# Attention stage: depth of the row-maximum lookahead, the cost model that spreads its entries over the main steps, and the set-up of the ones rows

A Trainium2 kernel in raw Bass, reviewed for correctness before it was run.

## The reference

~~~python
import numpy as np
import jax
import jax.numpy as jnp
def _softmax(x, axis=-1):
    return jax.nn.softmax(x, axis=axis)
def _gelu(x):
    return jax.nn.gelu(x, approximate=True)
def _silu(x):
    return jax.nn.silu(x)
def _sigmoid(x):
    return jax.nn.sigmoid(x)
def _layernorm(x, axis=-1, eps=1e-05):
    m = jnp.mean(x, axis=axis, keepdims=True)
    v = jnp.var(x, axis=axis, keepdims=True)
    return (x - m) / jnp.sqrt(v + eps)
def _scatter_add(tgt, idx, src, axis=0):
    return tgt.at[idx].add(src)
def _segment_sum(src, seg, n):
    return jax.ops.segment_sum(src, seg, n)
kernel_name = 'mk_prb_d1_jaxref_r2_cb913a'
def setup_inputs(seed: int=0):
    np.random.seed(seed)
    _w = jnp.asarray
    def _L0_attn_setup():
        import jax, jax.numpy as jnp
        import numpy as np
        D_EMB = 512
        D_ATTN = 512
        NUM_HEADS = 16
        HEAD_DIM = D_ATTN // NUM_HEADS
        SEQ = 1024
        BS = 2
        key = jax.random.key(seed)
        ks = jax.random.split(key, 6)
        s = 1.0 / np.sqrt(D_EMB)
        return {'x': jax.random.normal(ks[0], (BS, SEQ, D_EMB), dtype=jnp.float32), 'W_q': jax.random.uniform(ks[1], (D_ATTN, D_EMB), jnp.float32, -s, s), 'W_k': jax.random.uniform(ks[2], (D_ATTN, D_EMB), jnp.float32, -s, s), 'W_v': jax.random.uniform(ks[3], (D_ATTN, D_EMB), jnp.float32, -s, s), 'W_o': jax.random.uniform(ks[4], (D_ATTN, D_ATTN), jnp.float32, -s, s), 'b_o': jax.random.uniform(ks[5], (D_ATTN,), jnp.float32, -s, s)}
    _L0_attn_in = _L0_attn_setup()
    def _L0_ffn_setup():
        import jax, jax.numpy as jnp
        import numpy as np
        DIM = 512
        def _reference_tuple_inner(x, W_r, W_k, W_v, mu_r, mu_k):
            B, T, C = x.shape
            x_prev = jnp.concatenate([jnp.zeros((B, 1, C), x.dtype), x[:, :-1, :]], axis=1)
            xr = mu_r * x + (1.0 - mu_r) * x_prev
            xk = mu_k * x + (1.0 - mu_k) * x_prev
            r = jax.nn.sigmoid(jnp.einsum('btc,dc->btd', xr, W_r))
            k = jnp.einsum('btc,dc->btd', xk, W_k)
            k_act = jnp.square(jax.nn.relu(k))
            out = r * jnp.einsum('btc,dc->btd', k_act, W_v)
            new_state = x[:, -1, :]
            return (out, new_state)
        key = jax.random.key(seed)
        ks = jax.random.split(key, 6)
        B, T, C = (8, 1024, DIM)
        x = jax.random.normal(ks[0], (B, T, C), dtype=jnp.float32)
        s = 1.0 / np.sqrt(C)
        W_r = jax.random.uniform(ks[1], (C, C), jnp.float32, -s, s)
        W_k = jax.random.uniform(ks[2], (C, C), jnp.float32, -s, s)
        W_v = jax.random.uniform(ks[3], (C, C), jnp.float32, -s, s)
        mu_r = jax.random.uniform(ks[4], (C,), jnp.float32)
        mu_k = jax.random.uniform(ks[5], (C,), jnp.float32)
        return {'x': x, 'W_r': W_r, 'W_k': W_k, 'W_v': W_v, 'mu_r': mu_r, 'mu_k': mu_k}
    _L0_ffn_in = _L0_ffn_setup()
    _d = {'L0_attn_x': _L0_attn_in['x'], 'L0_attn_W_q': _L0_attn_in['W_q'], 'L0_attn_W_k': _L0_attn_in['W_k'], 'L0_attn_W_v': _L0_attn_in['W_v'], 'L0_attn_W_o': _L0_attn_in['W_o'], 'L0_attn_b_o': _L0_attn_in['b_o'], 'L0_ffn_W_r': _L0_ffn_in['W_r'], 'L0_ffn_W_k': _L0_ffn_in['W_k'], 'L0_ffn_W_v': _L0_ffn_in['W_v'], 'L0_ffn_mu_r': _L0_ffn_in['mu_r'], 'L0_ffn_mu_k': _L0_ffn_in['mu_k']}
    _x0 = _d['L0_attn_x']
    _d['L0_attn_x'] = jax.random.normal(jax.random.fold_in(jax.random.key(seed), 1), (4, 2048, 512), dtype=_x0.dtype)
    del _x0
    return _d
def reference(L0_attn_x, L0_attn_W_q, L0_attn_W_k, L0_attn_W_v, L0_attn_W_o, L0_attn_b_o, L0_ffn_W_r, L0_ffn_W_k, L0_ffn_W_v, L0_ffn_mu_r, L0_ffn_mu_k):
    def _L0_attn_ref(x, W_q, W_k, W_v, W_o, b_o):
        import jax, jax.numpy as jnp
        import numpy as np
        D_EMB = 512
        D_ATTN = 512
        NUM_HEADS = 16
        HEAD_DIM = D_ATTN // NUM_HEADS
        SEQ = 1024
        BS = 2
        bs, seq_len, _ = x.shape
        q = jnp.einsum('bse,ae->bsa', x, W_q).reshape(bs, seq_len, NUM_HEADS, HEAD_DIM)
        k = jnp.einsum('bse,ae->bsa', x, W_k).reshape(bs, seq_len, NUM_HEADS, HEAD_DIM)
        v = jnp.einsum('bse,ae->bsa', x, W_v).reshape(bs, seq_len, NUM_HEADS, HEAD_DIM)
        q = q.transpose(0, 2, 1, 3)
        k = k.transpose(0, 2, 1, 3)
        v = v.transpose(0, 2, 1, 3)
        scores = jnp.einsum('bhqd,bhkd->bhqk', q, k)
        causal = jnp.tril(jnp.ones((seq_len, seq_len), dtype=bool))
        scores = jnp.where(causal, scores, -jnp.inf)
        attn = jax.nn.softmax(scores / np.sqrt(HEAD_DIM), axis=-1)
        ctx = jnp.einsum('bhqk,bhkd->bhqd', attn, v)
        ctx = ctx.transpose(0, 2, 1, 3).reshape(bs, seq_len, D_ATTN)
        return jnp.einsum('bsa,oa->bso', ctx, W_o) + b_o
    def _L0_ffn_ref(x, W_r, W_k, W_v, mu_r, mu_k):
        import jax, jax.numpy as jnp
        import numpy as np
        DIM = 512
        def _reference_tuple_inner(x, W_r, W_k, W_v, mu_r, mu_k):
            B, T, C = x.shape
            x_prev = jnp.concatenate([jnp.zeros((B, 1, C), x.dtype), x[:, :-1, :]], axis=1)
            xr = mu_r * x + (1.0 - mu_r) * x_prev
            xk = mu_k * x + (1.0 - mu_k) * x_prev
            r = jax.nn.sigmoid(jnp.einsum('btc,dc->btd', xr, W_r))
            k = jnp.einsum('btc,dc->btd', xk, W_k)
            k_act = jnp.square(jax.nn.relu(k))
            out = r * jnp.einsum('btc,dc->btd', k_act, W_v)
            new_state = x[:, -1, :]
            return (out, new_state)
        return _reference_tuple_inner(x, W_r, W_k, W_v, mu_r, mu_k)[0]
    x = L0_attn_x
    xn = _layernorm(x, axis=-1)
    x = x + _L0_attn_ref(xn, L0_attn_W_q, L0_attn_W_k, L0_attn_W_v, L0_attn_W_o, L0_attn_b_o) + _L0_ffn_ref(xn, L0_ffn_W_r, L0_ffn_W_k, L0_ffn_W_v, L0_ffn_mu_r, L0_ffn_mu_k)
    return x
_drawn_inputs = setup_inputs
def setup_inputs(seed=0):
    import zlib
    import numpy as np
    out = dict(_drawn_inputs(seed))
    spreads = {}
    factors = {'L0_attn_W_q': 6.755, 'L0_attn_W_k': 6.449, 'L0_ffn_W_r': 3.158, 'L0_ffn_mu_r': 6.455}
    for name, (base, spread) in spreads.items():
        noise = np.random.default_rng([zlib.crc32(name.encode()), seed]).standard_normal(out[name].shape)
        drawn = base * np.exp(spread * noise) if base else spread * noise
        out[name] = jnp.asarray(drawn.astype(out[name].dtype))
    for name, factor in factors.items():
        out[name] = (out[name] * factor).astype(out[name].dtype)
    return out
~~~

## The kernel before

This version passed the check below.

Parts that the change does not touch are left out, as marked.

~~~python
from contextlib import ExitStack
import concourse.bass as bass
from concourse import mybir
F32 = mybir.dt.float32
F32R = mybir.dt.float32r
BF16 = mybir.dt.bfloat16
ALU = mybir.AluOpType
ACT = mybir.ActivationFunctionType
AX_X = mybir.AxisListType.X
P = 128
B, T, D = 4, 2048, 512
H, HD = 16, 32
HG = P // HD
G = H // HG
BLK = 512
NB = T // BLK
ET = D // P
TT = BLK // P
QK_ROWS = 3 * HD
SCALE = float(HD) ** -0.5
EPS = 1e-5
MASKED = -1e30
FIRST = 1
DMA_FIRST = 16
# ... lines 25 to 29 left out
def project_and_ffn(nc, x, w_t, b_o, mu_r, mu_k, q_hi, q_lo, k_hi, k_lo, v_all, part):
    NT = 2 * G + 4 * TT
    RING = 6
    Q0, K0, V0, R0, C0, F0 = 0, G, 2 * G, 2 * G + TT, 2 * G + 2 * TT, 2 * G + 3 * TT
    NS = 4
    with ExitStack() as ctx:
        def sb(name, shape, dt=F32):
            return ctx.enter_context(nc.sbuf_tensor(name, shape, dt))
        def sem(name):
            return ctx.enter_context(nc.semaphore(name))
# ... lines 40 to 63 left out
        ring = [ctx.enter_context(nc.psum_tensor(f"ring{s}", [P, BLK], F32)) for s in range(RING)]
        tps = [ctx.enter_context(nc.psum_tensor(f"tps{s}", [P, BLK], F32)) for s in range(2)]
# ... lines 66 to 103 left out
        LAST_READER = [(qk_done, Q0, 2 * G), (v_done, V0, TT), (tanh_done, R0, TT), (relu_done, C0, TT),
                       (f_done, F0, TT)]
        def wait_ring(eng, n0, m):
            i, blk = n0
            prev = blk * NT + m - RING
            for done, first, count in LAST_READER:
                if prev < 0:
                    eng.wait_ge(done, i * (NB * count) + FIRST)
                elif first <= prev % NT < first + count:
                    eng.wait_ge(done, i * (NB * count) + prev // NT * count + prev % NT - first + 1 + FIRST)
        with nc.Block() as block:
            @block.sync
            def _(sp):
# ... lines 117 to 128 left out
                with sp.Fori(0, B) as i:
                    for blk in range(NB):
                        for m in range(2 * G):
                            c = blk * 2 * G + m
                            g = m % G
                            hi, lo = (q_hi, q_lo) if m < K0 else (k_hi, k_lo)
                            rows = bass.ds(i * (G * P) + g * P, P)
                            sp.wait_ge(qk_done, i * (NB * 2 * G) + c + 1 + FIRST)
# ... lines 137 to 151 left out
                        nxt = blk + 2
                        row = i * T + nxt * BLK if nxt < NB else ((i + 1) % B) * T + (nxt - NB) * BLK
                        sp.dma_start(xb[blk % 2][:], x[bass.ds(row, BLK), :].rearrange("(t p) d -> p t d", p=P)
                                     ).then_inc(x_ld[blk % 2], 16)
# ... lines 156 to 162 left out
            @block.gpsimd
            def _(pool):
                nc.gpsimd.memset(ident[:], 1.0).then_inc(ones_set, 1)
                pool.wait_ge(ones_set, 1)
                nc.gpsimd.affine_select(out=ident[:], in_=ident[:], compare_op=ALU.is_equal, fill=0.0, base=0,
                                        pattern=[[-1, P]], channel_multiplier=1).then_inc(ident_set, 1)
                pool.wait_ge(small_ld, 48)
                def residual(buf, n):
                    pool.wait_ge(xn_done, n)
                    for t in range(TT):
                        nc.gpsimd.tensor_tensor(buf[:, t, :], buf[:, t, :], bias[:], ALU.add).then_inc(res_done, 1)
                residual(xb[0], TT)
                with pool.Fori(0, B) as i:
                    for blk in range(NB):
                        n = i * NB + blk
                        residual(xb[(blk + 1) % 2], (n + 2) * TT)
                        for t in range(TT):
                            c = blk * TT + t
                            pool.wait_ge(f_done, i * (NB * TT) + c + 1 + FIRST)
                            pool.wait_ge(res_done, (n + 1) * TT)
                            nc.gpsimd.tensor_tensor(f_out[c % 2][:], f_out[c % 2][:], xb[blk % 2][:, t, :],
                                                    ALU.add).then_inc(part_done, 1)
            @block.scalar
            def _(act):
# ... lines 187 to 208 left out
                with act.Fori(0, B) as i:
                    for blk in range(NB):
# ... lines 211 to 239 left out
                        for t in range(TT):
                            act.wait_ge(tile_done, tile0 + C0 + t + 1)
                            if t >= 2:
                                act.wait_ge(clo_done, n * TT + t - 1 + FIRST)
                            else:
                                act.wait_ge(clo_done, n * TT + FIRST)
                            nc.scalar.activation(relu[t % 2][:], ring[(blk * NT + C0 + t) % RING][:], ACT.Relu)\
# ... lines 247 to 252 left out
            def _(dve):
# ... lines 254 to 287 left out
                with dve.Fori(0, B) as i:
                    for blk in range(NB):
# ... lines 290 to 322 left out
                        if blk < NB - 1:
                            nc.vector.tensor_copy(xf[:, :, 0:1], xf[:, :, BLK:BLK + 1]).then_inc(col_zero, 1)
                        else:
                            nc.vector.memset(xf[:, :, 0:1], 0.0).then_inc(col_zero, 1)
                        s = (blk + 1) % 2
                        moments(xb[s], s, i * 32 + (16 if s else 32) + 16 * ((blk - (1 - s)) // 2 if s else (blk - 1) // 2), n + 1)
                        split_tile(6)
                        split_tile(7)
# ... lines 331 to 358 left out
                        for t in range(TT):
                            c = blk * TT + t
                            dve.wait_ge(tile_done, tile0 + F0 + t + 1)
                            dve.wait_ge(part_stored[c % 2], i * (NB * TT // 2 * 16) + 16 * (c // 2) + DMA_FIRST)
                            nc.vector.tensor_tensor(f_out[c % 2][:], ring[(blk * NT + F0 + t) % RING][:],
                                                    gate[:, t, :], ALU.mult).then_inc(f_done, 1)
            @block.tensor
            def _(pe):
                def transposes(n, first=False):
                    pe.wait_ge(xn_done, (n + 1) * TT)
                    for e in range(ET):
                        if e >= 2:
                            pe.wait_ge(xf_done, n * ET + e - 1)
                        elif e == 0 and not first:
                            pe.wait_ge(xf_done, n * ET)
                        for t in range(TT):
                            last = nc.tensor.transpose(tps[e % 2][:, t * P:(t + 1) * P], xn[:, t, e * P:(e + 1) * P],
                                                       ident[:])
                        last.then_inc(t_done, 1)
                def product(n0, m, pairs, operand=None):
                    wait_ring(pe, n0, m)
                    out = ring[(n0[1] * NT + m) % RING]
                    for k, (lhs, rhs) in enumerate(pairs):
                        if operand and k % 3 == 0:
                            pe.wait_ge(operand[0], operand[1] + k // 3 + 1)
                        last = nc.tensor.matmul(out[:], lhs, rhs, start=(k == 0), stop=(k == len(pairs) - 1))
                    last.then_inc(tile_done, 1)
                def channels_out(a, w, cols):
                    return [(wx[:, e, cols], ax[:, e, :]) for e in range(ET)
                            for wx, ax in ((w_hi[w], a[0]), (w_hi[w], a[1]), (w_lo[w], a[0]))]
                def tokens_out(a, w, cols):
                    return [(ax[:, e, cols], wx[:, e, :]) for e in range(ET)
                            for ax, wx in ((a[0], w_hi[w]), (a[0], w_lo[w]), (a[1], w_hi[w]))]
                a, b = (a_hi, a_lo), (b_hi, b_lo)
                tile = [slice(t * P, (t + 1) * P) for t in range(4)]
                pe.wait_ge(ident_set, 1)
                transposes(0, first=True)
                pe.wait_ge(w_split, 6)
                with pe.Fori(0, B) as i:
                    for blk in range(NB):
                        n = i * NB + blk
                        n0 = (i, blk)
                        for g in range(G):
                            product(n0, Q0 + g, channels_out(a, 0, tile[g]), (xlo_done, n * ET) if g == 0 else None)
                        for g in range(G):
                            product(n0, K0 + g, channels_out(a, 1, tile[g]))
                        for t in range(TT):
                            product(n0, V0 + t, tokens_out(a, 2, tile[t]))
                        pe.wait_ge(mlo_done, n * 2 + 1 + FIRST)
                        for t in range(TT):
                            product(n0, R0 + t, tokens_out(b, 3, tile[t]))
                        pe.wait_ge(mlo_done, n * 2 + 2 + FIRST)
                        for t in range(TT):
                            product(n0, C0 + t, channels_out(a, 4, tile[t]))
                        transposes(n + 1)
                        for t in range(TT):
                            product(n0, F0 + t, tokens_out(b, 5, tile[t]),
                                    (clo_done, n * TT + FIRST) if t == 0 else None)
def attention(nc, q_hi, q_lo, k_hi, k_lo, v_all, ctx_t):
    NG = B * G
    KT = T // P
    STEPS = [TT * (j + 1) for j in range(NB)]
    S0 = [sum(STEPS[:j]) for j in range(NB)]
    NSTEP = sum(STEPS)
    NPAIR = NSTEP // 2
    NPR = 4
    NX = 3
    ENTRY = []
    for j in range(NB):
        chunks = [(j, h, r, c) for h in range(HG) for r in range(TT) for c in range(j + 1)]
        ENTRY += chunks[:2 * NX] + ([(j - 1,)] if j else []) + chunks[2 * NX:]
    ENTRY.append((NB - 1,))
    NENT = len(ENTRY)
    TAKEN = [sum(len(x) > 1 for x in ENTRY[:e + 1]) for e in range(NENT)]
    NTAKE = TAKEN[-1]
    AHEAD = 76
    ROWS_AHEAD = sum(len(x) == 1 for x in ENTRY[:AHEAD])
    def share_out():
        pieces = []
        for n in range(NSTEP):
            j = max(j for j in range(NB) if S0[j] <= n)
            r = n - S0[j] - j * TT
            w = BLK - max(r, 0) * P
            qk = max(w, 2 * P) + (P if r >= 0 else 0)
            pieces += [qk, qk, 4 * w, qk, qk, 4 * w if n % 2 else 0]
        cost = [0 if len(x) == 1 else 140 + (BLK if x[3] < x[0] else (x[2] + 1) * P)
                for x in ENTRY[AHEAD:] + ENTRY[:AHEAD]]
        out, done, spent = [], 0, 0
        for x in pieces:
            spent += x
            until = done
            while until < NENT and sum(cost[:until + 1]) * sum(pieces) <= spent * sum(cost):
                until += 1
            out.append((AHEAD + done, AHEAD + until))
            done = until
        out[-1] = (out[-1][0], AHEAD + NENT)
        return out
    SHARE = share_out()
    NPIECE = len(SHARE) // NSTEP
    def step(x):
        over, n = divmod(x, NSTEP)
        j = max(j for j in range(NB) if S0[j] <= n)
        return over, j, n - S0[j], n
    def unit_ended(x, last):
        over, j, kt, n = step(x)
        return over * NB + j if x >= 0 and kt == STEPS[j] - 1 and not (last and over == 2) else None
    PEEL = 6
    NPAIRS = NG // 2
    PAIR = 2 * NSTEP
    def entries_of(x, last):
        over, j, kt, n = step(x)
        pieces = [[(over + p // NENT, p % NENT) for p in range(*SHARE[n * NPIECE + k])] for k in range(NPIECE)]
        return [[x for x in piece if not (last and x[0] >= 2)] for piece in pieces]
    def bank(place, period):
        return place % period % NX
    def bank_before(place, period):
        at = place % period
        return place - NX if at >= NX else place - at - 1 - (period - 1 - at) % NX
    with ExitStack() as ctx:
        def sb(name, shape, dt=F32):
            return ctx.enter_context(nc.sbuf_tensor(name, shape, dt))
        def sem(name):
            return ctx.enter_context(nc.semaphore(name))
        qs = [sb(f"q_stack{s}", [P, HG, T], F32R) for s in range(2)]
        ks = [sb(f"k_stack{s}", [P, HG, T], F32R) for s in range(2)]
        vs = [sb(f"v_group{s}", [P, KT, P]) for s in range(2)]
        pr = [sb(f"probs{s}", [P, HG, BLK]) for s in range(NPR)]
        o_sb = [sb(f"o_sb{s}", [P, BLK]) for s in range(2)]
        s_sb = [sb(f"s_sb{s}", [P, BLK]) for s in range(2)]
        o_n = [sb(f"o_norm{s}", [P, BLK]) for s in range(2)]
        tri = sb("tri", [P, BLK])
        junk = [sb(f"junk{s}", [P, BLK]) for s in range(NX)]
        m_part = sb("m_part", [P, HG * TT, NB])
        m_neg = [sb(f"m_neg{s}", [P, HG * TT]) for s in range(2)]
        m_row = [sb(f"m_row{s}", [HG * TT, P], F32R) for s in range(2)]
        ident = sb("ident2", [P, P])
        ident_b = sb("ident_b", [P, P], BF16)
        tri_b = sb("tri_b", [P, P], BF16)
        ones = sb("ones", [P, HD])
        sT = [ctx.enter_context(nc.psum_tensor(f"scores_t{h}", [P, BLK], F32)) for h in range(NX)]
        mx = [ctx.enter_context(nc.psum_tensor(f"scores{s}", [P, BLK], F32)) for s in range(NX)]
        o_ps = ctx.enter_context(nc.psum_tensor("o_ps", [P, BLK], F32))
        s_ps = ctx.enter_context(nc.psum_tensor("s_ps", [P, BLK], F32))
        q_ld = [[sem(f"q_loaded{s}{j}") for j in range(NB)] for s in range(2)]
        kv_ld = [[sem(f"kv_loaded{s}{j}") for j in range(NB)] for s in range(2)]
        m_ld = [sem(f"m_loaded{j}") for j in range(NB)]
        o_st = [sem(f"o_stored{s}") for s in range(2)]
        cst0 = sem("const_base")
        cst = sem("const_ready")
        one_rows = sem("one_rows_ready")
        mm_done = sem("chunk_done")
        mx_freed = sem("chunk_taken")
        neg_done = sem("m_neg_ready")
        row_done = sem("m_row_ready")
        qk_done = sem("scores_t_done")
        ex_done = sem("probs_done")
        pv_done = sem("pv_done")
        pair_done = sem("pair_added")
        sm_done = sem("sum_done")
        o_cp = sem("o_copied")
        s_cp = sem("s_copied")
        rc_done = sem("recip_done")
        on_done = sem("o_norm_done")
        with nc.Block() as block:
            def load_q(sp, g, par, j):
                src = [a[bass.ds(g * P, P), j * BLK:(j + 1) * BLK].rearrange("(h d) t -> d h t", h=HG)
                       for a in (q_hi, q_hi, q_lo)]
# ... lines 526 to 530 left out
                       for a in (k_hi, k_lo, k_hi)]
                for c in range(3):
                    sp.dma_start(ks[par][c * HD:(c + 1) * HD, :, j * BLK:(j + 1) * BLK].bitcast(F32), src[c]
                                 ).then_inc(kv_ld[par][j], 16)
                sp.dma_start(vs[par][:, j * TT:(j + 1) * TT, :],
                             v_all[bass.ds(g * T + j * BLK, BLK), :].rearrange("(t p) c -> p t c", p=P)
                             ).then_inc(kv_ld[par][j], 16)
            def store_m(sp, mg, par, j):
                u = j % 2
                sp.wait_ge(row_done, mg * NB + j + 1)
                for h in range(HG):
                    sp.dma_start(qs[par][QK_ROWS:QK_ROWS + 1, h, j * BLK:(j + 1) * BLK].bitcast(F32),
                                 m_row[u][h * TT:(h + 1) * TT, :].bitcast(F32)).then_inc(m_ld[j], 16)
            @block.sync
            def _(sp):
                start_counters(sp, [on_done], o_st)
                for j in range(NB):
                    load_kv(sp, 0, 0, j)
                    load_q(sp, 0, 0, j)
                for j in range(NB):
                    load_kv(sp, 1, 1, j)
                    load_q(sp, 1, 1, j)
                for j in range(ROWS_AHEAD):
                    store_m(sp, 0, 0, j)
                def store_o(g0, u):
                    par, j = divmod(u, NB)
                    sp.wait_ge(on_done, g0 * NB + u + 1 + FIRST)
                    sp.dma_start(ctx_t[bass.ds((g0 + par) * P, P), j * BLK:(j + 1) * BLK], o_n[u % 2][:]
                                 ).then_inc(o_st[u % 2], 16)
                def body(g0, last):
                    for par in range(2):
                        g = g0 + par
                        for j in range(NB):
                            u = par * NB + j
                            if not last:
                                if j == NB - 1:
                                    for c in range(NB - 1):
                                        sp.wait_ge(pv_done, g * NSTEP + S0[j] + (c + 1) * TT)
                                        load_kv(sp, g + 2, par, c)
                            if u >= 1:
                                store_o(g0, u - 1)
                            if j < NB - ROWS_AHEAD:
                                store_m(sp, g, par, ROWS_AHEAD + j)
                            elif not (last and par == 1):
                                store_m(sp, g + 1, 1 - par, j - (NB - ROWS_AHEAD))
                            if not last:
                                sp.wait_ge(qk_done, g * (NSTEP * HG) + (S0[j] + STEPS[j]) * HG)
                                load_q(sp, g + 2, par, j)
                        if not last:
                            sp.wait_ge(pv_done, (g + 1) * NSTEP)
                            load_kv(sp, g + 2, par, NB - 1)
                    store_o(g0, 2 * NB - 1)
                with sp.Fori(0, NPAIRS - 1) as i:
                    body(2 * i, False)
                body(NG - 2, True)
                for s in range(2):
                    sp.wait_ge(o_st[s], NG * NB // 2 * 16 + DMA_FIRST)
            @block.gpsimd
            def _(pool):
                nc.gpsimd.memset(ones[:], 1.0).then_inc(cst, 1)
                nc.gpsimd.memset(ident[:], 1.0).then_inc(cst0, 1)
                nc.gpsimd.memset(tri[:], 0.0).then_inc(cst0, 1)
                nc.gpsimd.memset(ident_b[:], 1.0).then_inc(cst0, 1)
                nc.gpsimd.memset(tri_b[:], 0.0).then_inc(cst0, 1)
                pool.wait_ge(cst0, 4)
                nc.gpsimd.affine_select(out=ident_b[:], in_=ident_b[:], compare_op=ALU.is_equal, fill=0.0, base=0,
                                        pattern=[[-1, P]], channel_multiplier=1).then_inc(cst, 1)
                nc.gpsimd.affine_select(out=tri_b[:], in_=tri_b[:], compare_op=ALU.is_ge, fill=MASKED, base=0,
                                        pattern=[[1, P]], channel_multiplier=-1).then_inc(cst, 1)
                nc.gpsimd.affine_select(out=ident[:], in_=ident[:], compare_op=ALU.is_equal, fill=0.0, base=0,
                                        pattern=[[-1, P]], channel_multiplier=1).then_inc(cst, 1)
                nc.gpsimd.affine_select(out=tri[:, BLK - P:BLK], in_=tri[:, BLK - P:BLK], compare_op=ALU.is_ge,
                                        fill=MASKED, base=0, pattern=[[-1, P]], channel_multiplier=1).then_inc(cst, 1)
                pool.wait_ge(cst, 5)
                for s in range(2):
                    pool.wait_ge(one_rows, s)
                    nc.gpsimd.memset(ks[s][QK_ROWS:QK_ROWS + 1, :, :].bitcast(F32), 1.0).then_inc(one_rows, 1)
                pool.wait_ge(one_rows, 2)
                def at(g0, x, last):
                    over, j, kt, n = step(x)
                    g = g0 + over
                    if n % 2 == 1 and not (last and over == 2):
                        col = max(kt - j * TT, 0) * P
                        pool.wait_ge(ex_done, (g * NSTEP + n + 1) * HG)
                        pool.wait_ge(pv_done, g * NSTEP + n)
                        even, odd = pr[(x - 1) % NPR], pr[x % NPR]
                        nc.gpsimd.tensor_tensor(even[:, :, col:], even[:, :, col:], odd[:, :, col:], ALU.add)\
                            .then_inc(pair_done, 1)
                    u = unit_ended(x - 6, last)
                    if u is not None:
                        pool.wait_ge(rc_done, (g0 * NB + u + 1) * TT)
                        pool.wait_ge(o_st[u % 2], (g0 * NB + u - u % 2) * 8 + DMA_FIRST)
                        nc.gpsimd.tensor_tensor(o_n[u % 2][:], o_sb[u % 2][:], s_sb[u % 2][:], ALU.mult)\
                            .then_inc(on_done, 1)
                for x in range(PEEL):
                    at(0, x, False)
                with pool.Fori(0, NPAIRS - 1) as i:
                    for x in range(PEEL, PAIR + PEEL):
                        at(2 * i, x, False)
                for x in range(PEEL, PAIR + PEEL):
                    at(NG - 2, x, True)
            @block.scalar
            def _(act):
                def at(g0, x, last):
                    over, j, kt, n = step(x)
                    g = g0 + over
                    if not (last and over == 2):
                        col = max(kt - j * TT, 0) * P
                        if x >= NPR:
                            act.wait_ge(sm_done, g0 * NPAIR + (x - NPR) // 2 + 1)
                        for h in range(HG):
                            act.wait_ge(qk_done, (g * NSTEP + n) * HG + h + 1)
                            nc.scalar.activation(pr[x % NPR][:, h, col:], sT[bank(x * HG + h, PAIR * HG)][:, col:],
                                                 ACT.Exp, scale=SCALE).then_inc(ex_done, 1)
                    u = unit_ended(x - 1, last)
                    if u is not None:
                        act.wait_ge(on_done, g0 * NB + max(u - 1, 0) + FIRST)
                        act.wait_ge(pv_done, g0 * NSTEP + x)
                        nc.scalar.activation(o_sb[u % 2][:], o_ps[:], ACT.Copy).then_inc(o_cp, 1)
                    u = unit_ended(x - 2, last)
                    if u is not None:
                        act.wait_ge(sm_done, g0 * NPAIR + (x - 1) // 2)
                        nc.scalar.activation(s_sb[u % 2][:], s_ps[:], ACT.Copy).then_inc(s_cp, 1)
                for x in range(PEEL):
                    at(0, x, False)
                with act.Fori(0, NPAIRS - 1) as i:
                    for x in range(PEEL, PAIR + PEEL):
                        at(2 * i, x, False)
                for x in range(PEEL, PAIR + PEEL):
                    at(NG - 2, x, True)
            @block.vector
            def _(dve):
                dve.wait_ge(cst, 5)
                def take(mg0, over, e, first=False):
                    mg = mg0 + over
                    s = bank(over * NENT + e - AHEAD, 2 * NENT)
                    dve.wait_ge(mm_done, mg * NENT + e + 1)
                    if len(ENTRY[e]) == 1:
                        j, = ENTRY[e]
                        if j >= 2:
                            dve.wait_ge(m_ld[j - 2], (mg + 1) * (HG * 16))
                        elif not first:
                            dve.wait_ge(m_ld[j + 2], mg * (HG * 16))
                        nc.vector.tensor_copy(m_row[j % 2][:], mx[s][0:HG * TT, 0:P]).then_inc(row_done, 1)
                        return
                    j, h, r, c = ENTRY[e]
                    if (h, r, c) == (0, 0, 0) and not (first and j == 0):
                        dve.wait_ge(neg_done, mg * NB + j)
                    dst = m_part[:, h * TT + r, c:c + 1]
                    if c < j:
                        nc.vector.tensor_reduce(dst, mx[s][:], AX_X, ALU.max).then_inc(mx_freed, 1)
                    else:
                        w = (r + 1) * P
                        dve.nop(nofuse=True)
                        nc.vector.tensor_tensor_reduce(
                            out=junk[s][:, 0:w], in0=mx[s][:, 0:w], in1=tri[:, BLK - w:BLK], scale=1.0,
                            scalar=MASKED, op0=ALU.add, op1=ALU.max, accum_out=dst).then_inc(mx_freed, 1)
                    if (h, r, c) == (HG - 1, TT - 1, j):
                        dve.wait_ge(mx_freed, mg * NTAKE + TAKEN[e])
                        nc.vector.tensor_reduce(m_neg[j % 2][:], m_part[:, :, 0:j + 1], AX_X, ALU.max,
                                                negate=True).then_inc(neg_done, 1)
                for e in range(AHEAD):
                    take(0, 0, e, first=True)
                def at(g0, x, last):
# ... lines 695 to 711 left out
            def _(pe):
                pe.wait_ge(cst, 5)
                def entry(i, over, e, first=False):
                    mpar, mg = over % 2, 2 * i + over
                    place = over * NENT + e - AHEAD
                    dst = mx[bank(place, 2 * NENT)]
                    if not (first and e < NX):
                        og, oe = divmod(bank_before(place, 2 * NENT) + AHEAD, NENT)
                        if len(ENTRY[oe]) == 1:
                            pe.wait_ge(row_done, (2 * i + og) * NB + ENTRY[oe][0] + 1)
                        else:
                            pe.wait_ge(mx_freed, (2 * i + og) * NTAKE + TAKEN[oe])
                    if len(ENTRY[e]) == 1:
                        j, = ENTRY[e]
                        pe.wait_ge(neg_done, mg * NB + j + 1)
                        nc.tensor.transpose(dst[0:HG * TT, 0:P], m_neg[j % 2][:], ident[:]).then_inc(mm_done, 1)
                        return
                    j, h, r, c = ENTRY[e]
                    if (h, r, c) == (0, 0, 0):
                        pe.wait_ge(kv_ld[mpar][j], (i + over // 2 + 1) * 64)
                        pe.wait_ge(q_ld[mpar][j], (i + over // 2 + 1) * 48)
                    w = BLK if c < j else max((r + 1) * P, 2 * P)
                    q0 = j * BLK + r * P
                    nc.tensor.matmul(dst[:, 0:w], qs[mpar][0:QK_ROWS, h, q0:q0 + P],
                                     ks[mpar][0:QK_ROWS, h, c * BLK:c * BLK + w], start=True, stop=True)\
                        .then_inc(mm_done, 1)
                def scores(g0, x, h):
# ... lines 739 to 741 left out
                    dst = sT[bank(q, PAIR * HG)]
                    if kt == 0 and h == 0:
                        pe.wait_ge(m_ld[j], (g0 + over + 1) * (HG * 16))
                    if q >= NX:
                        pe.wait_ge(ex_done, g0 * (NSTEP * HG) + bank_before(q, PAIR * HG) + 1)
                    col = min(max(kt - j * TT, 0) * P, BLK - 2 * P)
                    last = nc.tensor.matmul(dst[:, col:], ks[par][0:QK_ROWS + 1, h, kt * P:(kt + 1) * P],
                                            qs[par][0:QK_ROWS + 1, h, j * BLK + col:(j + 1) * BLK],
# ... lines 750 to 755 left out
                def side_by_side(dst, x, lhs):
                    over, j, kt, n = step(x)
                    col = max(kt - j * TT, 0) * P
                    for h in range(HG):
                        last = nc.tensor.matmul(dst[h * HD:(h + 1) * HD, col:], lhs[h], pr[x % NPR][:, h, col:],
                                                start=(kt == 0), stop=(kt >= STEPS[j] - (1 if dst is o_ps else 2)))
                    return last
                def weigh(g0, x):
                    over, j, kt, n = step(x)
                    pe.wait_ge(ex_done, (g0 * NSTEP + x + 1) * HG)
                    if kt == 0 and x > 0:
                        pe.wait_ge(o_cp, (g0 + over) * NB + j)
                    side_by_side(o_ps, x, [vs[over % 2][:, kt, h * HD:(h + 1) * HD] for h in range(HG)])\
                        .then_inc(pv_done, 1)
                def total(g0, x):
                    over, j, kt, n = step(x)
                    if kt == 0 and x > 0:
                        pe.wait_ge(s_cp, (g0 + over) * NB + j)
                    pe.wait_ge(pair_done, g0 * NPAIR + x // 2 + 1)
                    side_by_side(s_ps, x, [ones[:]] * HG).then_inc(sm_done, 1)
                def at(i, g0, x, last):
                    entries = entries_of(x, last)
                    def begin(piece):
                        for over, e in entries[piece]:
                            entry(i, over, e)
                    live = not (last and x >= PAIR)
                    if live:
                        scores(g0, x, 0)
                        begin(0)
                        scores(g0, x, 1)
                        begin(1)
                    if x >= 1 and not (last and x > PAIR):
                        weigh(g0, x - 1)
                    if live:
# ... lines 790 to 793 left out
                        begin(4)
                    if x >= 3 and x % 2 == 1 and not (last and x - 3 >= PAIR):
                        total(g0, x - 3)
                    if live:
                        begin(5)
                for e in range(AHEAD):
                    entry(0, 0, e, first=True)
                pe.wait_ge(one_rows, 2)
                for x in range(PEEL):
                    at(0, 0, x, False)
# ... lines 804 to 808 left out
def project_out(nc, ctx_t, w_o, part, out):
    NBLK = B * NB
    with ExitStack() as ctx:
        def sb(name, shape, dt=F32):
            return ctx.enter_context(nc.sbuf_tensor(name, shape, dt))
        def sem(name):
            return ctx.enter_context(nc.semaphore(name))
# ... lines 816 to 822 left out
        ps = [ctx.enter_context(nc.psum_tensor(f"out_ps{s}", [P, D], F32)) for s in range(2 * TT)]
# ... lines 824 to 829 left out
        clo = sem("ctx_lo_ready")
        done = sem("out_tile_done")
        added = sem("out_added")
        stored = [sem(f"out_stored{s}") for s in range(2)]
        with nc.Block() as block:
            @block.sync
            def _(sp):
                start_counters(sp, [clo, done, added], stored)
                sp.dma_start(w_raw[:], w_o.rearrange("(t p) a -> p t a", p=P)).then_inc(w_ld, 16)
                with sp.Fori(0, B) as i:
                    for j in range(NB):
# ... lines 841 to 843 left out
                        if j >= 2:
                            sp.wait_ge(clo, n - 1 + FIRST)
                        else:
                            sp.wait_ge(clo, i * NB + FIRST)
                        sp.dma_start(c_raw[s][:], ctx_t[bass.ds(i * (G * P), G * P), j * BLK:(j + 1) * BLK]
# ... lines 849 to 855 left out
            def _(act):
                act.wait_ge(w_ld, 16)
                nc.scalar.activation(w_hi[:], w_raw[:], ACT.Copy).then_inc(whi, 1)
                with act.Fori(0, B) as i:
                    for j in range(NB):
# ... lines 861 to 863 left out
                        act.wait_ge(c_ld[s], half * 16 + 16)
                        act.wait_ge(done, (i * NB + max(j - 1, 0)) * TT + FIRST)
                        nc.scalar.activation(c_hi[s][:], c_raw[s][:], ACT.Copy).then_inc(chi, 1)
                        if j >= 1:
# ... lines 868 to 873 left out
            @block.gpsimd
            def _(pool):
                with pool.Fori(0, B) as i:
                    for j in range(NB):
                        s = j % 2
                        pool.wait_ge(chi, i * NB + j + 1)
                        nc.gpsimd.tensor_tensor(c_lo[s][:], c_raw[s][:], c_hi[s][:].bitcast(F32), ALU.subtract)\
                            .then_inc(clo, 1)
            @block.vector
            def _(dve):
                dve.wait_ge(whi, 1)
                nc.vector.tensor_tensor(w_lo[:], w_raw[:], w_hi[:].bitcast(F32), ALU.subtract).then_inc(wlo, 1)
                with dve.Fori(0, B) as i:
                    for j in range(NB):
# ... lines 888 to 891 left out
                        for t in range(TT):
                            dve.wait_ge(done, n * TT + t + 1 + FIRST)
                            nc.vector.tensor_tensor(res[s][:, t, :], ps[s * TT + t][:], res[s][:, t, :], ALU.add)\
                                .then_inc(added, 1)
            @block.tensor
            def _(pe):
                pe.wait_ge(wlo, 1)
                with pe.Fori(0, B) as i:
                    for j in range(NB):
                        s = j % 2
                        n = i * NB + j
                        pe.wait_ge(clo, n + 1 + FIRST)
                        pe.wait_ge(added, (i * NB + max(j - 1, 0)) * TT + FIRST)
                        for t in range(TT):
                            pairs = [(ax[:, e, t * P:(t + 1) * P], wx[:, e, :]) for e in range(ET)
                                     for ax, wx in ((c_hi[s], w_hi), (c_hi[s], w_lo), (c_lo[s], w_hi))]
                            for k, (lhs, rhs) in enumerate(pairs):
                                last = nc.tensor.matmul(ps[s * TT + t][:], lhs, rhs, start=(k == 0),
                                                        stop=(k == len(pairs) - 1))
                            last.then_inc(done, 1)
def build_program(nc, x, w_t, w_o, b_o, mu_r, mu_k, out):
    def scratch(name, shape, dt=F32):
        return nc.dram_tensor(name, shape, dt, kind="Internal").ap()
# ... lines 915 to 921 left out
def kernel(**inputs):
# ... lines 923 to 939 left out
    h = {k: nc.dram_tensor(f"in_{k}", v.shape, _mybir.dt.from_np(v.dtype), kind="ExternalInput").ap()
         for k, v in laid.items()}
    out = nc.dram_tensor("out_0", (B * T, D), _mybir.dt.float32, kind="ExternalOutput").ap()
# ... lines 943 to 946 left out
~~~

## The change

The attention stage computes row maxima for a group ahead of its softmax steps, as a list of score chunks and row transposes spread between the main matmuls. The change starts each group with 96 of its 164 entries already done instead of 76, so that the last row of maxima is ready well before its query block needs it. It also replaces the proportional split by a model in nanoseconds of TensorE and VectorE work, which holds entries back in the steps where VectorE computes reciprocals. A wait between the two independent memsets of the ones rows is dropped.

~~~diff
--- before.py
+++ after.py
@@ -430,25 +430,32 @@
     ENTRY.append((NB - 1,))
     NENT = len(ENTRY)
     TAKEN = [sum(len(x) > 1 for x in ENTRY[:e + 1]) for e in range(NENT)]
     NTAKE = TAKEN[-1]
-    AHEAD = 76
+    AHEAD = 96
     ROWS_AHEAD = sum(len(x) == 1 for x in ENTRY[:AHEAD])
     def share_out():
-        pieces = []
+        pe_work, dve_work = [], []
         for n in range(NSTEP):
             j = max(j for j in range(NB) if S0[j] <= n)
             r = n - S0[j] - j * TT
             w = BLK - max(r, 0) * P
-            qk = max(w, 2 * P) + (P if r >= 0 else 0)
-            pieces += [qk, qk, 4 * w, qk, qk, 4 * w if n % 2 else 0]
-        cost = [0 if len(x) == 1 else 140 + (BLK if x[3] < x[0] else (x[2] + 1) * P)
-                for x in ENTRY[AHEAD:] + ENTRY[:AHEAD]]
-        out, done, spent = [], 0, 0
-        for x in pieces:
-            spent += x
+            qk = (max(w, 2 * P) + (P if r >= 0 else 0)) / 2.4
+            pe_work += [qk, qk, 4 * w / 2.4, qk, qk, 4 * w / 2.4 if n % 2 else 0]
+            dve_work += [0] * 5 + [820 if 1 <= n - S0[j] <= TT else 0]
+        cost = []
+        for x in ENTRY[AHEAD:] + ENTRY[:AHEAD]:
+            if len(x) == 1:
+                cost.append(900 if x[0] == NB - 1 else 250)
+            else:
+                cost.append(80 + (BLK if x[3] < x[0] else (x[2] + 1) * P) / 0.96)
+        rate = (sum(cost) + sum(dve_work)) / sum(pe_work)
+        out, done, spare = [], 0, 0
+        for a, b in zip(pe_work, dve_work):
+            spare += a * rate - b
             until = done
-            while until < NENT and sum(cost[:until + 1]) * sum(pieces) <= spent * sum(cost):
+            while until < NENT and cost[until] <= spare:
+                spare -= cost[until]
                 until += 1
             out.append((AHEAD + done, AHEAD + until))
             done = until
         out[-1] = (out[-1][0], AHEAD + NENT)
@@ -602,9 +609,8 @@
                 nc.gpsimd.affine_select(out=tri[:, BLK - P:BLK], in_=tri[:, BLK - P:BLK], compare_op=ALU.is_ge,
                                         fill=MASKED, base=0, pattern=[[-1, P]], channel_multiplier=1).then_inc(cst, 1)
                 pool.wait_ge(cst, 5)
                 for s in range(2):
-                    pool.wait_ge(one_rows, s)
                     nc.gpsimd.memset(ks[s][QK_ROWS:QK_ROWS + 1, :, :].bitcast(F32), 1.0).then_inc(one_rows, 1)
                 pool.wait_ge(one_rows, 2)
                 def at(g0, x, last):
                     over, j, kt, n = step(x)
~~~

## The check

The check is the build for the chip, then a run in the instruction-level simulator with its race detector on. The run must end, and the outputs must be finite and agree with the reference within bounds. The ways it can end:

A. it passes
B. a data race: two accesses to the same memory (SBUF, PSUM or DRAM) that nothing orders, a PSUM bank conflict among them
C. a semaphore race: a wait that different increments can meet, or an increment or clear that is not ordered with a wait and can change what the wait sees
D. deadlock or hang: instructions wait on each other for ever, whether the build finds the cycle, the simulator stops, or the run times out
E. NaN or inf turns up in an output or on the way
F. wrong values: finite, but they differ from the reference by more than the check allows
G. a read of memory that was never written or still holds another tile's data, or an access out of bounds
H. the build refuses the kernel: no space, an operand or instruction that the hardware rules do not allow, or a check of the builder such as low-precision accumulation
I. the chip stops the program with an error

## The review, before the run

**Entry list.** `ENTRY` holds 16, 32, 48 and 64 chunks plus four rows, so `NENT` = 164 and `NTAKE` = 160. The rows `(0,)`, `(1,)`, `(2,)`, `(3,)` sit at 22, 55, 104 and 163. Both 76 and 96 fall among the j=2 chunks (up to 97), so `ROWS_AHEAD` stays 2 and the order of `store_m` calls on the sync queue does not change.

**Placement against need (deadlock).** Row `(2,)` must precede step 12 in PE order and row `(3,)` must precede step 24. Otherwise `pe.wait_ge(m_ld[j], ...)` in `scores` blocks the engine that should produce the row.
- `pe_work` sums to about 75,947, `dve_work` to 12,300 and `cost` to about 86,983, so `rate` is about 1.307.
- Entries 96 to 104 cost 4,757. The accumulated spare is about 4,479 after step 1 and 5,053 after step 2, so `(2,)` lands in step 2.
- Entries 96 to 163 cost 38,430. The spare is about 21,590 after step 11, 37,280 after step 18 and 40,620 after step 19, so `(3,)` lands in step 19. The old split put it near step 23.
- The next group's `(0,)` lands near step 23 and `(1,)` near step 31. They are needed at steps 40 and 44.
- Negative `spare` only delays entries. The final `out[-1]` assignment sweeps up any rounding remainder.

**mx banks.** The period is 328, and 328 % 3 = 1.
- The prologue places are -96 to -1, that is 232 to 327, so the first three entries use banks 1, 2 and 0. They are distinct, so skipping their wait is safe.
- At the wrap, `bank_before` maps places 0, 1, 2 to -1, -3, -2, which are entries 95, 93 and 94. All are chunks in the same banks, 0, 1 and 2.
- PE waits on `mx_freed` with `TAKEN[oe]`, or on `row_done` for a row. DVE computes the same bank in `take`, and `junk[s]` reuse is ordered through the same chain.

**m_part, m_neg, m_row.**
- `m_part` reuse is held by `neg_done` at each (0,0,0) chunk.
- `m_neg[j % 2]` is rewritten only after DVE has taken the row that read it.
- `m_row` waits on `m_ld[j - 2]` or `m_ld[j + 2]`. Row `(2,)` in step 2 needs `store_m(g, 0)`, issued in group g-1. Row `(0,)` of g+1 needs `store_m(g, 2)`, issued at j=0 of group g.

**q, k, v loads.** Entry 98 (first j=3 chunk) now runs in step 0 of its group and needs `kv_ld[mpar][3]`. That load is issued once `pv_done` reaches the end of group g-2, early in group g-1. Overwrites wait on `qk_done` from the block's own unit or on `pv_done` from unit 3, later in PE order than every entry that reads the block.

**Sync queue.** `store_m(g, 3)` holds the queue until about step 19. Until then pool needs only the stores of earlier units: `o_st[1]` at step 5 (not in the first group), `o_st[0]` at step 9 and `o_st[1]` at step 17. All precede that wait in the queue.

**VectorE reciprocals.** This is the least trusted place, because the body of the VectorE `at` is not shown. If it waited for `s_cp` at the start of a unit's second step, PE could issue only three entries before `total` and would stall on the fourth. The old split already put four entries (92 to 95) ahead of `total` in step 5 and passed. The shown cost model also charges the reciprocals at piece 5, after `total`. With that order, the PE progress each reciprocal needs comes first whatever the split.

**Ones rows.** The two memsets write different tensors, `ks[0]` and `ks[1]`, on a partition no load touches. Pool and PE both wait for `one_rows` of 2, the full count. The four `cst0` increments before `pool.wait_ge(cst0, 4)` have the same form.

**Numerics and shapes.** Each chunk, mask and reduction is unchanged; only its time and bank move. PSUM use stays at eight banks.

Chances: A 0.89, B 0.02, C 0.02, D 0.04, E 0.005, F 0.01, G 0.005, H 0.005, I 0.005.

Forecast: A

## The result

The version passed the check.

## An earlier try

An earlier version of this change deadlocked:

~~~text
DeadlockException: Deadlock detected!
simulate(): machine quiescent with 6 timeline(s) still parked — deadlock:
  core 0 I-10667: parked on SemWait { wait: SyncWait { sync_type: semaphore, id: 174, ant_name: Some("scores_t_done"), wait_mode: sem_ge_reg, wait_value: None, wait_reg: Some("Activation_tmp_10664") }, receive_overhead_ns: 8 }
  core 0 I-31306: parked on SemWait { wait: SyncWait { sync_type: semaphore, id: 175, ant_name: Some("probs_done"), wait_mode: sem_ge_reg, wait_value: None, wait_reg: Some("Pool_tmp_8698") }, receive_overhead_ns: 8 }
  core 0 I-31474: parked on DeviceAcquire { device: Engine { engine: Activation, component: WAIT_STAGE }, role: OTHER, parts: DeviceParts { mask: 65535, mode: 0 } }
  core 0 I-31883: parked on SemWait { wait: SyncWait { sync_type: semaphore, id: 170, ant_name: Some("chunk_done"), wait_mode: sem_ge_reg, wait_value: None, wait_reg: Some("DVE_tmp_16179") }, receive_overhead_ns: 11 }
  core 0 I-32362: parked on SemWait { wait: SyncWait { sync_type: semaphore, id: 164, ant_name: Some("m_loaded3"), wait_mode: sem_ge_reg, wait_value: None, wait_reg: Some("PE_tmp_21723") }, receive_overhead_ns: 12 }
[cut]
~~~

From that version to this one:

~~~diff
--- before.py
+++ after.py
@@ -425,19 +425,19 @@
     NX = 3
     ENTRY = []
     for j in range(NB):
         chunks = [(j, h, r, c) for h in range(HG) for r in range(TT) for c in range(j + 1)]
         ENTRY += chunks[:2 * NX] + ([(j - 1,)] if j else []) + chunks[2 * NX:]
     ENTRY.append((NB - 1,))
     NENT = len(ENTRY)
     TAKEN = [sum(len(x) > 1 for x in ENTRY[:e + 1]) for e in range(NENT)]
     NTAKE = TAKEN[-1]
-    AHEAD = 76
+    AHEAD = 96
     ROWS_AHEAD = sum(len(x) == 1 for x in ENTRY[:AHEAD])
     def share_out():
         pe_work, dve_work = [], []
         for n in range(NSTEP):
             j = max(j for j in range(NB) if S0[j] <= n)
             r = n - S0[j] - j * TT
             w = BLK - max(r, 0) * P
             qk = (max(w, 2 * P) + (P if r >= 0 else 0)) / 2.4
             pe_work += [qk, qk, 4 * w / 2.4, qk, qk, 4 * w / 2.4 if n % 2 else 0]
~~~

## Which parts matter

Each of these was run through the same check:

- the change without its part at lines 606 to 606 (from `pool.wait_ge(one_rows, s)`) of the kernel before: passed the check

## Why

**The deadline that decides.** `scores` for the first step of query block 3 (step 24) does `pe.wait_ge(m_ld[j], (g0 + over + 1) * (HG * 16))`. The chain behind `m_ld[3]` is: PE transposes row `(3,)` (entry 163), VectorE `take` copies it and raises `row_done`, and `store_m` writes it. The transpose comes from PE itself, so its `entry` must precede `scores(g0, 24, 0)` in PE's program order.

Nothing in `share_out` knows this deadline. It accumulates `spare += a * rate - b`, releases an entry when `cost[until] <= spare`, and sweeps any rest into the last piece.

**The earlier try.** It had the same cost model with `AHEAD = 76`.
- Entries 76 to 163 cost about 49,097.
- At the end of step 23, PE work sums to 44,160, which at a rate of 1.3073 gives 57,730. Eleven reciprocal charges take off 9,020, leaving about 48,710.
- That covers every entry up to 162 (48,197), but the row with its charge of 900 misses by about 390.
- Each of the first two pieces of step 24 adds about 279, so the row falls in piece 1.

In `at`, PE runs `scores(g0, x, 0)`, `begin(0)`, `scores(g0, x, 1)`, `begin(1)`. The wait sits in the first call and the transpose in the last, so PE waits for an instruction behind it in its own stream.

The log agrees. PE is parked on `m_loaded3` and VectorE on `chunk_done`. An Activation timeline is parked on `scores_t_done` and Pool on `probs_done`. The sixth timeline is cut. The register values are not printed; by the count, the first group's step 24 already stops.

**This version.** With `AHEAD = 96`, twenty more chunks are issued before the group's first step: in the prologue for the first group, in the steps of the group before for the others. Entries 96 to 163 cost 38,430, against a spare of about 37,280 after step 18 and 40,620 after step 19. Row `(3,)` is issued in step 19, five steps early. Row `(2,)` lands in step 2 and is needed at step 12.

The kernel before, also at 76, did not charge the reciprocals and gave rows cost 0. By the same count its row `(3,)` came in step 22. The model alone therefore moved the row by two steps, which was the whole margin.

**What moved with the lookahead.** Both 76 and 96 lie between rows `(1,)` at 55 and `(2,)` at 104. `ROWS_AHEAD` stays 2 and the sync queue keeps its order. The `mx` banks follow `bank(place, 2 * NENT)`. At the wrap, places 0, 1 and 2 find their predecessors at -1, -3 and -2, which are entries 95, 93 and 94 in the same banks. PE waits on `mx_freed` for each. An `AHEAD` past 104 would change `ROWS_AHEAD` and with it the store order; that was not run.

**The ones rows.** The two memsets write `ks[0]` and `ks[1]`, which are different tensors, and every consumer waits for the full count of 2. The version that keeps `pool.wait_ge(one_rows, s)` also passed, so this part decides nothing for the check.

**Not settled.** No run shows the smallest safe `AHEAD`. By the count, 77 still leaves the row in step 24 and 78 brings it into step 23; neither was run. The VectorE `at` body is left out, so its waits are covered only by the pass.

## On a chip

The order of the entries in PE's stream is fixed when the program is built, so by the code this cycle can neither appear nor vanish with the chip's timing. No run shown times the model's nanosecond figures on a chip, so any gain in speed is open. The Trainium skill's "GPSIMD Engine Reference" says consecutive Pool instructions do not wait for each other across cores; the two memsets that lost their wait write different tensors, so by the code this does no harm.

## The review in hindsight

The forecast was right. The deciding step was to treat each row as a deadline in PE order ("Row `(2,)` must precede step 12 in PE order and row `(3,)` must precede step 24") and to count row `(3,)` into step 19. The same count applied to `AHEAD = 76` gives step 24, piece 1, which is the deadlock that occurred.

Two remarks need care, though neither is wrong. "Negative `spare` only delays entries" is harmless here because the delays were part of the count; a delay of row `(3,)` into step 24 is exactly what hangs PE. And the reciprocals in VectorE were named as the place deserving least trust because that code is not shown; the earlier try shows that at 76 the point that failed was the placement of row `(3,)`, which the review had counted for 96. A smaller point: the old split put that row in step 22 by count, not "near step 23".

## What to carry to other kernels

When a cost model decides where producer instructions go in an engine's stream, and the same engine later waits for what they produce, treat each such wait as a deadline and count the position of its producer. A model that only spreads load can push the producer behind the wait, as 76 entries of lookahead with the new costs did, for want of about 390 ns of the model's time. Recount after any change to costs, rate or lookahead, because each of them can move later entries.
